# A change to a kernel

A Trainium2 kernel in raw Bass. Each change is traced through the code before it is run; then its result is given, and at the end why.

## The inputs

From the reference program:

~~~python
kernel_name = 'mk_conv_preact_d2_conv_nchw512_r2_31fa46'
~~~

The reference program's inputs, by name, type and shape:

~~~text
x: float32 [8, 256, 32, 32]
L0_conv_w_sta: float32 [128, 256, 1, 1]
L0_conv_b_sta: float32 [128]
L0_conv_w_cv1: float32 [256, 512, 1, 1]
L0_conv_b_cv1: float32 [256]
L0_conv_w_cv2: float32 [256, 512, 1, 1]
L0_conv_b_cv2: float32 [256]
L0_conv_w_cvend: float32 [256, 512, 1, 1]
L0_conv_b_cvend: float32 [256]
L0_conv_w_dwh: float32 [512, 1, 1, 3]
L0_conv_b_dwh: float32 [512]
L0_conv_w_dwv: float32 [512, 1, 3, 1]
L0_conv_b_dwv: float32 [512]
L0_conv_w_ddwh: float32 [512, 1, 1, 3]
L0_conv_b_ddwh: float32 [512]
L0_conv_w_ddwv: float32 [512, 1, 3, 1]
L0_conv_b_ddwv: float32 [512]
L0_conv_w_c1: float32 [512, 512, 1, 1]
L0_conv_b_c1: float32 [512]
L1_conv_w1: float32 [256, 256]
L1_conv_w2: float32 [256, 256]
~~~

## The kernel

This version passes the check below. Parts that the changes do not touch are left out, as marked.

~~~python
# ... lines 1 to 3 stand in the diff
F32 = mybir.dt.float32
F32R = mybir.dt.float32r
# ... lines 6 to 12 stand in the diff
CT = C // P
H = W = 32
N = H * W
HALF = 512
C4 = 512
KT = C4 // P
LEVELS = 3
# ... lines 20 to 31 stand in the diff
        self.sem, self.per, self.credit = sem, per, credit
    def at(self, image, k):
        return image * self.per + k + self.credit
class Steps:
    def __init__(self, eng, counted, image, k=0):
        self.eng, self.counted, self.image, self.k = eng, counted, image, k
    def did(self, ins):
        self.k += 1
        ins.then_inc(self.counted.sem, 1)
    def wait(self):
        self.eng.wait_ge(self.counted.sem, self.counted.at(self.image, self.k))
MIX = 8
def wait(eng, sig, image, k):
    eng.wait_ge(sig.sem, sig.at(image, k))
def image2d(ap):
    return ap.rearrange("p (h w) -> p h w", w=W)
class Chain:
    def __init__(self, ctx, nc):
        def sb(name, shape):
            return ctx.enter_context(nc.sbuf_tensor(name, shape, F32))
# ... lines 52 to 54 left out
        self.wide = sb("wide", [P, LEVELS + 1, N])
        self.pairs = sb("pairs", [P, H, WP])
        self.tall = sb("tall", [P, H + 4, W])
        self.work_a = sb("work_a", [P, (H + 2) * W])
        self.work_b = sb("work_b", [P, N])
        self.loaded = counted("loaded", 16)
        self.zeroed = counted("zeroed", LEVELS)
        self.done = counted("done", MIX * LEVELS)
        self.summed = counted("summed", 6 * LEVELS)
        self.turned = counted("turned", LEVELS)
# ... lines 65 to 67 left out
        self.borders = ctx.enter_context(nc.semaphore("chain_borders"))
        self.gate = ctx.enter_context(nc.semaphore("chain_gate"))
        self.n_borders = 2 + 2
    def borrow(self, ctx):
        def sb(name, shape):
            return ctx.enter_context(self.nc.sbuf_tensor(name, shape, F32))
        self.zero = sb("zero", [P, H, WP])
        self.tall_sum = sb("tall_sum", [P, H + 4, W])
        self.sum_a = sb("sum_a", [P, (H + 2) * W])
        self.sum_b = sb("sum_b", [P, H, W])
# ... lines 78 to 85 left out
    def zero_first(self, act):
        wait(act, self.loaded, 0, 16)
        self.zero_level(0)
    def zero_next(self, act, level):
        wait(act, self.done, 0, MIX * level)
        act.sem_inc(self.gate, 1)
        self.zero_level(level)
    def zero_level(self, level):
        self.nc.scalar.copy(self.zero[:, :, 2:2 + W], self.inner(level)).then_inc(self.zeroed.sem, 1)
    def turned_hi(self, act, i, level, slot, hi):
        wait(act, self.turned, i, level + 1)
        self.nc.scalar.copy(hi, slot).then_inc(self.hi_done.sem, 1)
# ... lines 98 to 116 stand in the diff
        own.did(self.nc.gpsimd.tensor_tensor(out, in0, in1, ALU.add))
    def sum_rows(self):
        return self.sum_a[:, :].rearrange("p (h w) -> p h w", w=W)
    def maxima(self, dve, i, level, *steps):
        src, pairs, tall = self.inner(level), self.pairs, self.tall
        m4, four = image2d(self.work_b[:, :]), image2d(self.work_a[:, 0:N])
        mv = self.work_a[:, :].rearrange("p (h w) -> p h w", w=W)
        for step in steps or range(MIX - 1):
            own = Steps(dve, self.done, i, MIX * level + step)
            if step == 0:
                wait(dve, self.loaded, i, 16)
# ... lines 128 to 140 left out
    def row_maxima(self, dve, i, level):
        self.maxima(dve, i, level, *range(4))
    def column_maxima(self, dve, i, level):
        self.maxima(dve, i, level, *range(4, MIX - 1))
    def larger(self, own, out, in0, in1, first=False):
# ... lines 146 to 148 left out
    def mixture(self, dve, i, level, sums):
        own = Steps(dve, self.done, i, MIX * level + MIX - 1)
# ... lines 151 to 154 left out
    def mixture_of_sums(self, dve, level):
        wait(dve, self.summed, 0, 6 * (level + 1))
        self.mixture(dve, 0, level, self.sum_b[:, :, :])
# ... lines 158 to 160 left out
class Pooled:
    ORDER = (0, 2, 1, 3)
    def __init__(self, ctx, nc, levels, chain):
        self.nc, self.chain = nc, chain
        self.second = ctx.enter_context(nc.sbuf_tensor("pooled", [P, N], F32))
        self.shared = ctx.enter_context(nc.sbuf_tensor("q_all", [P, KT, N], F32R))
# ... lines 167 to 173 stand in the diff
    def load_second(self, sp, i):
        sp.dma_start(self.second[:, :], self.levels[i, :, 2]).then_inc(self.second_in.sem, 16)
    def load_others(self, sp, i):
        sp.dma_start(self.shared[:, 2:4].bitcast(F32), self.levels[i, :, 1:LEVELS + 1:2]).then_inc(self.others_in.sem, 16)
    def hi(self, k):
        return {0: self.other[:, 2], 1: self.shared[:, 0], 2: self.other[:, 0], 3: self.shared[:, 1]}[k]
    def lo(self, k):
        return {0: self.other[:, 3], 1: self.shared[:, 2], 2: self.other[:, 1], 3: self.shared[:, 3]}[k]
    def raw(self, k):
        if k == 0:
            return self.chain.inner(0)
        return image2d(self.second[:, :] if k == 2 else self.lo(k).bitcast(F32))
    def split_hi(self, act, i, n):
        k = self.ORDER[n]
        wait(act, {0: self.chain.loaded, 2: self.second_in}.get(k, self.others_in), i, 16)
        self.nc.scalar.copy(image2d(self.hi(k)), self.raw(k)).then_inc(self.hi_done.sem, 1)
    def split_lo(self, dve, i, n):
        k = self.ORDER[n]
# ... lines 192 to 213 stand in the diff
        spread = sb("spread", [P, B * CT])
        rstd = sb("rstd", [P, B * CT])
        shift = sb("shift", [P, B * CT])
        ps = ctx.enter_context(nc.psum_tensor("ps_a", [P, 2, N], F32))
# ... lines 218 to 224 stand in the diff
        dev_done = sem("a_dev_done")
        var_done = sem("a_var_done")
        eps_done = sem("a_eps_done")
# ... lines 228 to 230 left out
        split_done, low_done = sem("a_split_done"), sem("a_low_done")
        xn_done = sem("a_xn_done")
        sta_done = sem("a_sta_done")
        stem_done = sem("a_stem_done")
        max_done = sem("a_max_done")
        box_ready = sem("a_box_ready")
        stored = pooled.stored
        block = ctx.enter_context(nc.Block())
        x_v = x.rearrange("b (t p) h w -> b p t (h w)", p=P)
        group = B // 2
        def of_group(g):
            return slice(g * group * CT, (g + 1) * group * CT)
        def rows(k):
            return w[k].rearrange("(t p) o -> p t o", p=P)
        @block.sync
        def _(sp):
# ... lines 247 to 266 stand in the diff
                     (keep["columns"][:, :], w["columns"]), (keep["ident"][:, :], consts["ident"])]
            for dst, src in loads:
                act.dma_start(dst, src).then_inc(sta_in, 16)
# ... lines 270 to 293 stand in the diff
                pe.wait_ge(mv_done, (g + 1) * group * CT)
                nc.tensor.matmul(ps_mean[:, of_group(g)], keep["group"][:, :], mv[:, of_group(g), 0],
                                 start=True, stop=True).then_inc(mean_done, 1)
                pe.wait_ge(dev_done, 3 * (g + 1))
                nc.tensor.matmul(ps_var[:, of_group(g)], keep["group"][:, :], spread[:, of_group(g)],
                                 start=True, stop=True).then_inc(var_done, 1)
            def convolve(n, u):
                pe.wait_ge(xn_done, CT * n + CT)
                pe.wait_ge(stem_done, n + 1)
                for h in range(2):
                    for k in range(CT):
                        last = nc.tensor.matmul(ps[:, u, h * HALF:(h + 1) * HALF], w_sta[:, k, :],
# ... lines 306 to 318 left out
        def _(pool):
            nc.gpsimd.memset(keep["minus_half"][:, :], -0.5).then_inc(rstd_done, 1)
            chain.set_sum_borders()
            pool.wait_ge(rstd_done, 1)
            def inverse_deviations(g):
                pool.wait_ge(eps_done, g + 1)
                nc.gpsimd.tensor_tensor(rstd[:, of_group(g)], spread[:, of_group(g)], keep["minus_half"][:, of_group(g)],
                                        ALU.pow).then_inc(rstd_done, 1)
# ... lines 327 to 338 stand in the diff
            def take_stats(i):
                dve.wait_ge(x_in[i], 16)
                for t in range(CT):
                    for h in range(2):
                        nc.vector.bn_stats(stats[:, i, t, h, :], x_all[:, i, t, h * HALF:(h + 1) * HALF]).then_inc(stats_done, 1)
            def deviations(g):
                part = of_group(g)
                dve.wait_ge(stats_done, (g + 1) * group * CT * 2)
# ... lines 347 to 357 left out
                nc.vector.tensor_scalar(spread[:, part], ps_var[:, part], 1e-5, None, ALU.add).then_inc(eps_done, 1)
            def shifts(g):
                part = of_group(g)
                dve.wait_ge(rstd_done, g + 2)
                nc.vector.scalar_tensor_tensor(shift[:, part], ps_mean[:, part], -1.0, rstd[:, part], ALU.mult, ALU.mult).then_inc(shift_done, 1)
                dve.wait_ge(shift_done, g + 1)
            def normalise(n):
                u = n % 2
                dve.wait_ge(sta_done, n + 1)
                for t in range(CT):
                    at = n * CT + t
                    nc.vector.tensor_scalar(xn[:, u, t], x_all[:, n, t], rstd[:, at:at + 1], shift[:, at:at + 1],
# ... lines 370 to 376 stand in the diff
            deviations(0)
            take_stats(group)
            shifts(0)
            normalise(0)
            normalise(1)
            for i in range(group + 1, B):
                take_stats(i)
                if i - group + 1 < group:
                    normalise(i - group + 1)
            deviations(1)
            maximum(0)
# ... lines 388 to 400 stand in the diff
    for part in (hi, lo):
        if part is lo:
            pe.wait_ge(*lo_ready)
        for k in range(N // P):
            first, end = max(rows * k - 2, 0), min(rows * k + rows + 2, H)
            for b in range(first // bank, (end - 1) // bank + 1):
                r0, r1 = max(first, b * bank), min(end, (b + 1) * bank)
                c0 = (r0 - (rows * k - 2)) * W
                last = nc.tensor.matmul(out[:, r0 * W:r1 * W], part[:, k * P:(k + 1) * P],
                                        box[:, c0:c0 + (r1 - r0) * W], start=(b not in started),
# ... lines 411 to 643 stand in the diff
    keep = {k: ctx.enter_context(nc.sbuf_tensor("k_" + k, v, F32)) for k, v in shapes.items()}
    at = 0
    for k, n in COLUMNS.items():
        keep[k] = keep["columns"][:, at:at + n]
        at += n
    keep["taps"] = keep["taps"].rearrange("p (s t k) -> p s t k", s=STAGES, t=KT)
    keep["b_taps"] = keep["b_taps"].rearrange("p (s t) -> p s t", s=STAGES)
    for k, (tiles, cols) in SPLIT.items():
        for part in ("_hi", "_lo"):
            keep[k + part] = ctx.enter_context(nc.sbuf_tensor("k_" + k + part, [P, tiles, cols], F32R))
    return keep
def constants():
    import numpy as np
    ident = np.eye(P, dtype=np.float32)
    group = np.kron(np.eye(P // GROUP), np.full((GROUP, GROUP), 1.0 / GROUP)).astype(np.float32)
# ... lines 659 to 661 left out
def columns(inputs):
    import numpy as np
    def tiles(a):
        return a.reshape(-1, P).T
    cols = [tiles(inputs["L0_conv_b_" + k]) for k in ("sta", "cv1", "cv2", "cvend", "c1")]
# ... lines 667 to 669 left out
    return np.ascontiguousarray(np.concatenate(cols, axis=1))
TILES = N // P
# ... lines 672 to 674 left out
def phase_c(nc, x, out, keep, levels, box, chain, pooled):
    with ExitStack() as ctx:
        def sb(name, shape, dt=F32):
            return ctx.enter_context(nc.sbuf_tensor(name, shape, dt))
# ... lines 679 to 683 left out
        f_all = sb("f_all", [P, KT, N], F32R)
        q_all = pooled.shared
        pooled.other = f_all
# ... lines 687 to 697 left out
        minus_max = sb("c_minus_max", [P, TILES])
# ... lines 699 to 709 left out
        ps_ot = ctx.enter_context(nc.psum_tensor("ps_ot", [P, HALF], F32))
        x_loaded = signal("x_loaded", 16)
        stored = signal("stored", 16)
# ... lines 713 to 718 left out
        c1 = signal("c1", KT)
# ... lines 720 to 722 left out
        cvend = signal("cvend", CT)
# ... lines 724 to 739 left out
        turned = signal("turned", TILES, credit=TILES)
# ... lines 741 to 802 left out
        def _(sp):
            def load_chain(i):
                sp.dma_start(chain.wide[:, 0], levels[i]).then_inc(chain.loaded.sem, 16)
            def step(i, conv, attn, chained):
                if chained:
                    wait(sp, cv, i, 2 * CT)
                    load_chain(i + 1)
                    if attn:
                        wait(sp, turned, i - 1, TILES)
                    pooled.load_second(sp, i + 1)
                if attn:
                    wait(sp, result, i - 1, TILES)
                    sp.dma_start(out_v[i - 1], x1[:, :, :]).then_inc(stored.sem, 16)
                    wait(sp, stored, i - 1, 16)
                if conv:
                    sp.dma_start(x1[:, :, :], x_v[i]).then_inc(x_loaded.sem, 16)
# ... lines 819 to 826 stand in the diff
            def step(i, conv, attn, chained):
                if attn:
                    wait(pool, norm, i - 1, 4)
                    nc.gpsimd.tensor_tensor(rstd[:, :], spread[:, :], keep["minus_half"][:, 0:CT], ALU.pow).then_inc(rstd_done.sem, 1)
            steps(pool, step)
        @block.tensor
        def _(pe):
# ... lines 834 to 839 left out
            def step(i, conv, attn, chained):
# ... lines 841 to 853 left out
                        last = nc.tensor.transpose(slot[:, cols(m)], chain.wide[:, level, cols(m)], keep["ident"][:, :])
# ... lines 855 to 867 left out
                            last = nc.tensor.matmul(slot[:, h * HALF:(h + 1) * HALF], keep["cv1"][:, k, cols(m)], rows,
                                                    start=(k == 0), stop=(k == KT - 1))
# ... lines 870 to 925 left out
                def turn(t):
                    wait(pe, prob_done, i - 1, t + 1)
                    slot = claim("t", t)
                    for m in range(N // P):
                        last = nc.tensor.transpose(slot[:, cols(m)], prob[:, cols(m)], keep["ident"][:, :])
                    last.then_inc(turned.sem, 1)
# ... lines 932 to 943 left out
                        last = nc.tensor.transpose(ps_ot[:, cols(d)], mixed[:, t % 2, cols(d)], keep["ident"][:, :])
                    last.then_inc(back.sem, 1)
                def group_sums(rhs, ps, sig):
                    nc.tensor.matmul(ps[:, 0:CT], keep["group"][:, :], rhs, start=True, stop=True).then_inc(sig.sem, 1)
# ... lines 948 to 1008 left out
                        product_split("c1", m, "c1", tiles_of(a_hi), tiles_of(a_lo), c1, ORDER, when(a_hi_done), when(a_lo_done))
# ... lines 1010 to 1024 left out
        def _(act):
            def step(i, conv, attn, chained):
# ... lines 1027 to 1038 left out
                def exponent(t):
                    wait(act, maxed, i - 1, t + 1)
                    if t:
                        wait(act, turned, i - 1, t)
                    else:
                        wait(act, pooled.lo_done, i - 1, 2)
                    nc.scalar.activation(prob[:, :], slots_of["s", t][:, :], ACT.Exp, bias=minus_max[:, t:t + 1],
                                         accum_out=row_sum[:, t:t + 1]).then_inc(prob_done.sem, 1)
# ... lines 1047 to 1136 left out
                if chained:
                    wait(act, c1, i, KT)
                    pooled.split_hi(act, i + 1, 0)
                    pooled.split_hi(act, i + 1, 1)
                if conv:
                    for m in range(CT):
                        wait(act, cvend, i, m + 1)
                        nc.scalar.activation(a[:, m], slots_of["ce", m][:, :], ACT.Silu, bias=keep["b_cvend"][:, m:m + 1]).then_inc(ended.sem, 1)
                        if chained and m == 0:
                            level_hi(2)
                            pooled.split_hi(act, i + 1, 2)
# ... lines 1148 to 1155 stand in the diff
            def step(i, conv, attn, chained):
                def outer_taps(n):
# ... lines 1158 to 1174 left out
                def maximum(t):
                    wait(dve, scores, i - 1, t + 1)
                    nc.vector.tensor_reduce(minus_max[:, t:t + 1], slots_of["s", t][:, :], AX, ALU.max, negate=True).then_inc(maxed.sem, 1)
# ... lines 1178 to 1193 left out
                    nc.vector.scalar_tensor_tensor(y[:, m], slots_of["c1", m][:, :], keep["b_c1"][:, m:m + 1], y[:, m],
                                                   ALU.add, ALU.mult).then_inc(gated.sem, 1)
# ... lines 1196 to 1333 left out
                if conv:
                    add_l0(1)
                    wait(dve, bn, i, 4)
                    dve.sem_inc(stats_gate, 1)
# ... lines 1338 to 1342 left out
def program(nc, x, w, consts, levels, out):
    with ExitStack() as ctx:
        keep = kept_tensors(ctx, nc)
        chain = Chain(ctx, nc)
        pooled = Pooled(ctx, nc, levels, chain)
        box = ctx.enter_context(nc.sbuf_tensor("box", [P, 8 * W], F32R))
# ... lines 1349 to 1362 stand in the diff
    for k in ("w1", "w2"):
        arrays["w_" + k] = np.ascontiguousarray(inputs["L1_conv_" + k].T)
    for k, v in constants().items():
        arrays["const_" + k] = v
    aps = {k: nc.dram_tensor("in_" + k, v.shape, F32, kind="ExternalInput").ap() for k, v in arrays.items()}
    levels = nc.dram_tensor("levels", ((LEVELS + 1) * B, P, N), F32, kind="Internal").ap()
# ... lines 1369 to 1371 left out
    consts = {k[6:]: v for k, v in aps.items() if k.startswith("const_")}
# ... lines 1373 to 1375 left out
~~~

## The check

Each version is built for the chip and then run in the instruction-level simulator with its race detector on. The run must end, and the outputs must be finite and agree with the reference within bounds. A version can fail by a data race, a semaphore race, a deadlock, NaN or inf, wrong values, a read of memory that it has not written, or a refusal by the build. The simulator fills memory that was never written with NaN and refuses most reads of bytes that still belong to an earlier tile. The race detector takes semaphore waits and drains, with what follows from them, as order. Queue order serves between TensorE's matmuls and transposes, except in the row-tile case below; on another engine it does not order a compute instruction's write after an earlier compute instruction's read, whatever the distance. It also counts as data races, when nothing orders them, two engines on one PSUM bank and 32-partition quadrant, reads included; two matmuls from different row tiles of one tiling mode into one bank and quadrant; and two Pool instructions in which different Q7 cores both read or both write the same 16 partitions, the cores being counted from each operand's start partition. A wait on an engine's compute instruction covers its earlier compute instructions. Most reads of SBUF or PSUM bytes last written under another tensor's name are refused, padding included.

## Change 1, to the kernel above

~~~diff
--- before.py
+++ after.py
@@ -1,3 +1,4 @@
+import math
 import concourse.bass as bass
 from concourse import mybir
 from contextlib import ExitStack
@@ -6,7 +7,6 @@
 ALU = mybir.AluOpType
 ACT = mybir.ActivationFunctionType
 AX = mybir.AxisListType.X
-RMAX = bass.bass_isa.ReduceOp.max
 P = 128
 B = 8
 C = 256
@@ -20,12 +20,14 @@
 WP = W + 4
 GROUP = C // 32
 T_POOL = 0.9
+EPS = 1e-6
 K2 = 25
 LOWEST = -3.4028235e38
 STAGES = 4
 COLUMNS = {"b_sta": 1, "b_cv1": CT, "b_cv2": CT, "b_cvend": CT, "b_c1": KT,
            "taps": STAGES * KT * 3, "b_taps": STAGES * KT}
 SPLIT = {"w1": (CT, C), "w2": (CT, C), "cvend": (KT, C), "c1": (KT, C4), "cv2": (KT, C)}
+STAGED = {"w1": (0, 1, 0, 512), "w2": (0, 1, 512, 1024), "cvend": (1, 2, 0, 1024), "c1": (2, 4, 0, 1024), "cv2": (4, 5, 0, 1024)}
 EXP_LN, SILU = "natural_log_exp_and_others", "silu_and_others"
 class Signal:
     def __init__(self, sem, per, credit=0):
@@ -98,19 +100,23 @@
     def turned_lo(self, dve, i, level, slot, hi, lo):
         wait(dve, self.hi_done, i, level + 1)
         self.nc.vector.tensor_tensor(lo, slot, hi.bitcast(F32), ALU.subtract).then_inc(self.lo_done.sem, 1)
-    def box_sums_start(self, pool, i, level):
-        wait(pool, self.zeroed, i, 1 + level)
-        own = Steps(pool, self.summed, i, 6 * level)
+    def box_sum_step(self, pool, i, level, step):
+        if step == 0:
+            wait(pool, self.zeroed, i, 1 + level)
+        own = Steps(pool, self.summed, i, 6 * level + step)
         sa = self.sum_a[:, :].rearrange("p (h w) -> p h w", w=WP - 2)
-        self.add(own, sa, self.zero[:, :, 0:WP - 2], self.zero[:, :, 1:WP - 1], first=True)
-        self.add(own, self.sum_b[:, :, :], sa[:, :, 0:W], sa[:, :, 2:W + 2])
-        self.add(own, self.tall_sum[:, 2:H + 2], self.sum_b[:, :, :], self.zero[:, :, 4:WP])
-        self.add(own, self.sum_rows(), self.tall_sum[:, 0:H + 2], self.tall_sum[:, 1:H + 3])
-    def box_sums_end(self, pool, i, level):
-        own = Steps(pool, self.summed, i, 6 * level + 4)
-        sv = self.sum_rows()
-        self.add(own, self.sum_b[:, :, :], sv[:, 0:H], sv[:, 2:H + 2])
-        self.add(own, self.sum_b[:, :, :], self.sum_b[:, :, :], self.tall_sum[:, 4:H + 4])
+        sv, tall, zero = self.sum_rows(), self.tall_sum, self.zero
+        sums = self.sum_b[:, :, :]
+        out, in0, in1 = ((sa, zero[:, :, 0:WP - 2], zero[:, :, 1:WP - 1]),
+                         (sums, sa[:, :, 0:W], sa[:, :, 2:W + 2]),
+                         (tall[:, 2:H + 2], sums, zero[:, :, 4:WP]),
+                         (sv, tall[:, 0:H + 2], tall[:, 1:H + 3]),
+                         (sums, sv[:, 0:H], sv[:, 2:H + 2]),
+                         (sums, sums, tall[:, 4:H + 4]))[step]
+        self.add(own, out, in0, in1, first=step == 0)
+    def box_sums(self, pool, i, level):
+        for step in range(6):
+            self.box_sum_step(pool, i, level, step)
     def add(self, own, out, in0, in1, first=False):
         if not first:
             own.wait()
@@ -167,7 +173,7 @@
         self.other = None
         self.second_in = Signal(ctx.enter_context(nc.semaphore("pooled_second_in")), 16)
         self.others_in = Signal(ctx.enter_context(nc.semaphore("pooled_others_in")), 16)
-        self.stored = [ctx.enter_context(nc.semaphore(f"stored{u}")) for u in range(2)]
+        self.stored = [ctx.enter_context(nc.semaphore(f"stored{n}")) for n in range(B)]
         self.hi_done = Signal(ctx.enter_context(nc.semaphore("pooled_hi")), KT)
         self.lo_done = Signal(ctx.enter_context(nc.semaphore("pooled_lo")), KT)
         self.levels = levels.rearrange("(l b) p n -> b p l n", b=B)
@@ -192,22 +198,20 @@
         wait(dve, self.hi_done, i, n + 1)
         self.nc.vector.tensor_tensor(image2d(self.lo(k)), self.raw(k), image2d(self.hi(k)).bitcast(F32),
                                      ALU.subtract).then_inc(self.lo_done.sem, 1)
-def phase_a(nc, x, w, consts, keep, levels, rmc, box, chain, pooled):
+def phase_a(nc, x, w, consts, keep, levels, x_all, rmc, box, chain, pooled):
     with ExitStack() as ctx:
         def sb(name, shape, dt=F32):
             return ctx.enter_context(nc.sbuf_tensor(name, shape, dt))
         def sem(name):
             return ctx.enter_context(nc.semaphore(name))
-        x_all = sb("x_all", [P, B, CT, N])
         xn = sb("xn", [P, 2, CT, N])
         w_sta = sb("w_sta", [P, CT, P])
         box_raw = sb("box_raw", [P, 8 * W])
-        stem = (pooled.second, chain.work_b)
-        raw, at = {}, 0
-        space = x_all[:, 0:3].rearrange("p b t n -> p (b t n)")
-        for k, (tiles, cols) in SPLIT.items():
-            raw[k] = space[:, at:at + tiles * cols].rearrange("p (t o) -> p t o", t=tiles)
-            at += tiles * cols
+        raw = {}
+        for k, (first, end, lo, hi) in STAGED.items():
+            raw[k] = x_all[:, first:end, 1, lo:hi]
+        def flat(tile, k):
+            return tile[:, :, :].rearrange("p (n t) o -> p n (t o)", n=STAGED[k][1] - STAGED[k][0])
         stats = sb("stats", [P, B, CT, 2, 6])
         mv = sb("mv", [P, B * CT, 2])
         dev = sb("dev", [P, B * CT])
@@ -218,7 +222,8 @@
         ps_mean = ctx.enter_context(nc.psum_tensor("ps_mean", [P, HALF], F32))
         ps_var = ctx.enter_context(nc.psum_tensor("ps_var", [P, HALF], F32))
         x_in = [sem(f"a_x_in{i}") for i in range(B)]
-        sta_in, weights_in, box_in = sem("a_sta_in"), sem("a_weights_in"), sem("a_box_in")
+        sta_in, cv1_in, box_in = sem("a_sta_in"), sem("a_cv1_in"), sem("a_box_in")
+        weights_in = {k: sem(f"a_{k}_in") for k in SPLIT}
         stats_done = sem("a_stats_done")
         mv_done = sem("a_mv_done")
         mean_done = sem("a_mean_done")
@@ -247,20 +252,18 @@
             for i in range(B):
                 sp.dma_start(x_all[:, i], x_v[i]).then_inc(x_in[i], 16)
             sp.dma_start(box_raw[:, :], consts["box"]).then_inc(box_in, 16)
-            sp.dma_start(keep["cv1"][:, :, :], rows("cv1")).then_inc(weights_in, 16)
-            sp.wait_ge(xn_done, 3 * CT)
+            sp.dma_start(keep["cv1"][:, :, :], rows("cv1")).then_inc(cv1_in, 16)
             for k in SPLIT:
-                sp.dma_start(raw[k], rows(k)).then_inc(weights_in, 16)
-            def store(n, u):
+                sp.wait_ge(xn_done, STAGED[k][1] * CT)
+                n = STAGED[k][1] - STAGED[k][0]
+                for j in range(n):
+                    sp.dma_start(raw[k][:, j].rearrange("p (t o) -> p t o", o=SPLIT[k][1]),
+                                 w[k].rearrange("(n t p) o -> n p t o", p=P, n=n)[j]).then_inc(weights_in[k], 16)
+            for n in range(B):
                 sp.wait_ge(stem_done, n + 3)
-                sp.dma_start(levels[n], stem[u][:, :]).then_inc(stored[u], 16)
-            store(0, 0)
-            store(1, 1)
-            sp.wait_ge(stored[0], 16)
-            sp.dma_start(chain.wide[:, 0], levels[0]).then_inc(chain.loaded.sem, 16)
-            with sp.Fori(1, B // 2) as pair:
-                for u in range(2):
-                    store(pair * 2 + u, u)
+                if n == 0:
+                    sp.dma_start(chain.wide[:, 0], x_all[:, 0, 0]).then_inc(chain.loaded.sem, 16)
+                sp.dma_start(levels[n], x_all[:, n, 0]).then_inc(stored[n], 16)
         @block.scalar
         def _(act):
             loads = [(keep["group"][:, :], consts["group"]), (w_sta[:, :, :], rows("sta")),
@@ -270,24 +273,30 @@
             nc.scalar.preload_act_table_set(SILU)
             act.wait_ge(sta_in, 16 * len(loads))
             act.sem_inc(stem_done, 2)
-            def silu(n, u):
+            def silu(n):
                 act.wait_ge(sta_done, n + 3)
-                if u is not n:
-                    act.wait_ge(max_done, n - 1)
-                nc.scalar.activation(stem[u][:, :], ps[:, u], ACT.Silu, bias=keep["b_sta"]).then_inc(stem_done, 1)
-            silu(0, 0)
-            silu(1, 1)
-            act.wait_ge(weights_in, 16 * (1 + len(SPLIT)))
+                nc.scalar.activation(x_all[:, n, 0], ps[:, n % 2], ACT.Silu, bias=keep["b_sta"]).then_inc(stem_done, 1)
+            def split(k):
+                act.wait_ge(weights_in[k], 16 * (STAGED[k][1] - STAGED[k][0]))
+                nc.scalar.copy(flat(keep[k + "_hi"], k), raw[k]).then_inc(split_done, 1)
+            for n in range(3):
+                silu(n)
+            act.wait_ge(chain.borders, chain.n_borders)
+            chain.zero_first(act)
+            silu(3)
+            act.wait_ge(cv1_in, 16)
             for k in range(1, KT):
                 nc.scalar.mul(keep["cv1"][:, k], keep["cv1"][:, k], T_POOL ** k).then_inc(scaled_done, 1)
-            for k in SPLIT:
-                nc.scalar.copy(keep[k + "_hi"][:, :, :], raw[k]).then_inc(split_done, 1)
-            act.wait_ge(chain.borders, chain.n_borders)
-            chain.zero_first(act)
-            with act.Fori(1, B // 2) as pair:
-                for u in range(2):
-                    act.wait_ge(stored[u], pair * 16)
-                    silu(pair * 2 + u, u)
+            split("w1")
+            split("w2")
+            silu(4)
+            split("cvend")
+            silu(5)
+            split("c1")
+            silu(6)
+            split("cv2")
+            chain.zero_next(act, 1)
+            silu(7)
         @block.tensor
         def _(pe):
             def statistics(g):
@@ -327,12 +336,12 @@
             def low_parts(names):
                 for k in names:
                     pool.wait_ge(split_done, list(SPLIT).index(k) + 1)
-                    nc.gpsimd.tensor_tensor(keep[k + "_lo"][:, :, :], raw[k], keep[k + "_hi"][:, :, :].bitcast(F32),
+                    nc.gpsimd.tensor_tensor(flat(keep[k + "_lo"], k), raw[k], flat(keep[k + "_hi"], k).bitcast(F32),
                                             ALU.subtract).then_inc(low_done, 1)
             inverse_deviations(0)
+            inverse_deviations(1)
+            chain.box_sums(pool, 0, 0)
             low_parts(("w1", "w2"))
-            inverse_deviations(1)
-            chain.box_sums_start(pool, 0, 0)
             low_parts(("cvend", "c1", "cv2"))
         @block.vector
         def _(dve):
@@ -370,7 +379,7 @@
                                             ALU.mult, ALU.add).then_inc(xn_done, 1)
             def maximum(n):
                 dve.wait_ge(stem_done, n + 3)
-                nc.vector.reduce_max(rmc[:, n:n + 1], stem[n % 2][:, :], AX).then_inc(max_done, 1)
+                nc.vector.reduce_max(rmc[:, n:n + 1], x_all[:, n, 0], AX).then_inc(max_done, 1)
             chain.set_max_borders()
             for i in range(group):
                 take_stats(i)
@@ -388,13 +397,18 @@
             shifts(1)
             normalise(group)
             maximum(1)
+            first_maxima = ((0, 1, 2), (3, 4), (5, 6))
             for n in range(group + 1, B):
                 maximum(n - 3)
                 normalise(n)
+                chain.maxima(dve, 0, 0, *first_maxima[n - group - 1])
             dve.wait_ge(box_in, 16)
             nc.vector.tensor_copy(box[:, :], box_raw[:, :]).then_inc(box_ready, 1)
-            for n in range(B - 3, B):
-                maximum(n)
+            maximum(B - 3)
+            chain.mixture_of_sums(dve, 0)
+            maximum(B - 2)
+            chain.maxima(dve, 0, 1, 0, 1, 2)
+            maximum(B - 1)
 def box_sum(nc, pe, box, out, hi, lo, lo_ready):
     rows, bank = P // W, HALF // W
     started = set()
@@ -411,233 +425,208 @@
                                         stop=(part is lo and k == N // P - 1), skip_group_check=True)
                 started.add(b)
     return last
-def phase_b(nc, keep, levels, rmc, box, chain, pooled):
+def phase_b(nc, keep, levels, x_all, rmc, box, chain, pooled):
     with ExitStack() as ctx:
         def sb(name, shape, dt=F32):
             return ctx.enter_context(nc.sbuf_tensor(name, shape, dt))
         def sem(name):
             return ctx.enter_context(nc.semaphore("b_" + name))
-        y_in = sb("y_in", [P, 2, N])
-        e = sb("e", [P, 2, N])
-        ey = sb("ey", [P, 2, N])
+        total = LEVELS * B
+        y = [x_all[:, n, 0] for n in range(B)]
+        e, ey, r = ([x_all[:, k + u, 1] for u in range(2)] for k in (0, 2, 4))
+        newton = x_all[:, 6, 1]
         e_hi = sb("e_hi", [P, 2, N], F32R)
         e_lo = sb("e_lo", [P, 2, N], F32R)
         ey_hi = sb("ey_hi", [P, 2, N], F32R)
         ey_lo = sb("ey_lo", [P, 2, N], F32R)
-        r = sb("r", [P, 2, N])
-        newton = sb("newton", [P, 2, N])
-        y_out = sb("y_out", [P, 2, N])
-        tile_max = sb("tile_max", [P, 1])
-        batch_max = sb("batch_max", [P, 1])
+        tile_max = sb("tile_max", [P, LEVELS])
+        batch_max = sb("batch_max", [P, LEVELS])
         minus_max = sb("minus_max", [P, 1])
-        eps = sb("eps", [P, 1])
-        ps_t = ctx.enter_context(nc.psum_tensor("ps_t", [P, 2, N], F32))
-        ps_e = ctx.enter_context(nc.psum_tensor("ps_e", [P, N], F32))
+        eps_shift = sb("eps_shift", [P, 1])
+        eps = sb("eps", [P, LEVELS])
+        ps_t = ctx.enter_context(nc.psum_tensor("ps_t", [P, N], F32))
+        ps_e = ctx.enter_context(nc.psum_tensor("ps_e", [P, 2, N], F32))
         ps_ey = ctx.enter_context(nc.psum_tensor("ps_ey", [P, N], F32))
-        loaded = [sem(f"loaded{u}") for u in range(2)]
         turned = sem("turned")
         exp_done, e_hi_done, e_lo_done = sem("exp_done"), sem("e_hi_done"), sem("e_lo_done")
         ey_done, ey_hi_done, ey_lo_done = sem("ey_done"), sem("ey_hi_done"), sem("ey_lo_done")
         sum_e_done, sum_ey_done = sem("sum_e_done"), sem("sum_ey_done")
-        r_done, newton_done, y_done = sem("r_done"), sem("newton_done"), sem("y_done")
-        col_max_done, tile_max_done = sem("col_max_done"), sem("tile_max_done")
-        batch_max_done, minus_max_done = sem("batch_max_done"), sem("minus_max_done")
-        eps_set, gate = sem("eps_set"), sem("gate")
+        log_done, r_done = sem("log_done"), sem("r_done")
+        residual_done, newton_done, y_done = sem("residual_done"), sem("newton_done"), sem("y_done")
+        tile_max_done, spread_done, batch_max_done = sem("tile_max_done"), sem("spread_done"), sem("batch_max_done")
+        shifts_done, eps_set = sem("shifts_done"), sem("eps_set")
         stored = pooled.stored
         block = ctx.enter_context(nc.Block())
-        def images(eng, head, step, tail, unroll_final=False):
-            def level_of(level, final):
-                def one(h, u, m=None):
-                    step(level, level * (B // 2) + h, h, u, m, behind=m != 0, ahead=2 if m is None else min(2, B - 1 - m), final=final)
-                head(level, final)
-                if final and unroll_final:
-                    for m in range(B):
-                        one(m // 2, m % 2, m)
-                else:
-                    one(0, 0, 0)
-                    with eng.Fori(0, B // 2 - 2) as h:
-                        one(h, 1)
-                        one(h + 1, 0)
-                    for m in range(B - 3, B):
-                        one(m // 2, m % 2, m)
-                tail(level, level * (B // 2) + B // 2, final)
-            with eng.Fori(0, LEVELS - 1) as level:
-                level_of(level, False)
-            level_of(LEVELS - 1, True)
+        def level_starts(s):
+            return s >= 0 and s % B == 0
         @block.sync
         def _(sp):
-            def load(q, u):
-                n = q * 2 + u
-                sp.wait_ge(turned, n + 1)
-                sp.wait_ge(stored[u], q * 16 + 16)
-                sp.dma_start(y_in[:, u], levels[n]).then_inc(loaded[u], 16)
-            def store(q, u):
-                n = q * 2 + u
-                sp.wait_ge(y_done, n + 3)
-                sp.dma_start(levels[n + B], y_out[:, u]).then_inc(stored[u], 16)
-            def head(level, final):
-                for u in range(2):
-                    load(level * (B // 2) + 1, u)
-                if final:
+            for m in range(total):
+                sp.wait_ge(y_done, m + 1)
+                sp.dma_start(levels[m + B], y[m % B]).then_inc(stored[m % B], 16)
+                if m == B + 1:
+                    sp.wait_ge(stored[0], 16 * 3)
                     pooled.load_second(sp, 0)
-            def step(level, q, h, u, m, behind, ahead, final):
-                if m is None or m < (B - 4 if final else B - 2):
-                    load(q + 2, u)
-                if final and m == 3:
-                    sp.wait_ge(stored[0], 16 * ((B // 2) * LEVELS + 1))
+                if m == 2 * B + 1:
+                    sp.wait_ge(stored[0], 16 * 4)
                     pooled.load_others(sp, 0)
-                if behind:
-                    store(q - 1 + u, 1 - u)
-            for u in range(2):
-                load(0, u)
-            images(sp, head, step, lambda level, q, final: store(q - 1, 1), unroll_final=True)
         @block.tensor
         def _(pe):
-            def turn(q, u):
-                n = q * 2 + u
-                pe.wait_ge(loaded[u], q * 16 + 16)
-                pe.wait_ge(ey_done, n + 1)
+            def turn(m):
+                if m >= B:
+                    pe.wait_ge(y_done, m - B + 1)
+                if m:
+                    pe.wait_ge(ey_done, m)
                 for k in range(N // P):
-                    last = nc.tensor.transpose(ps_t[:, u, k * P:(k + 1) * P], y_in[:, u, k * P:(k + 1) * P], keep["ident"][:, :])
+                    cols = slice(k * P, (k + 1) * P)
+                    last = nc.tensor.transpose(ps_t[:, cols], y[m % B][:, cols], keep["ident"][:, :])
                 last.then_inc(turned, 1)
-            def sum_e(q, u):
-                n = q * 2 + u
-                pe.wait_ge(e_hi_done, n + 1)
-                pe.wait_ge(newton_done, n * 2 + 1)
-                box_sum(nc, pe, box, ps_e, e_hi[:, u], e_lo[:, u], (e_lo_done, n + 1)).then_inc(sum_e_done, 1)
-            def sum_ey(q, u):
-                n = q * 2 + u
-                pe.wait_ge(ey_hi_done, n + 1)
-                pe.wait_ge(y_done, n + 2)
-                box_sum(nc, pe, box, ps_ey, ey_hi[:, u], ey_lo[:, u], (ey_lo_done, n + 3)).then_inc(sum_ey_done, 1)
-            def head(level, final):
-                for u in range(2):
-                    turn(level * (B // 2), u)
-            def step(level, q, h, u, m, behind, ahead, final):
-                sum_e(q, u)
-                if ahead == 2:
-                    turn(q + 1, u)
-                if behind:
-                    sum_ey(q - 1 + u, 1 - u)
-            pe.sem_inc(turned, 2)
-            pe.sem_inc(sum_ey_done, 2)
-            images(pe, head, step, lambda level, q, final: sum_ey(q - 1, 1))
+            def sum_e(m):
+                pe.wait_ge(e_hi_done, m + 1)
+                if m > 1:
+                    pe.wait_ge(newton_done, m - 1)
+                box_sum(nc, pe, box, ps_e[:, m % 2], e_hi[:, m % 2], e_lo[:, m % 2], (e_lo_done, m + 1)).then_inc(sum_e_done, 1)
+            def sum_ey(m):
+                pe.wait_ge(ey_hi_done, m + 1)
+                if m:
+                    pe.wait_ge(y_done, m)
+                box_sum(nc, pe, box, ps_ey, ey_hi[:, m % 2], ey_lo[:, m % 2], (ey_lo_done, m + 1)).then_inc(sum_ey_done, 1)
+            def spread_max(level):
+                pe.wait_ge(tile_max_done, level + 1)
+                nc.tensor.matmul(ps_e[:, 1, 0:P], tile_max[:, level:level + 1].to_broadcast([P, P]), keep["ident"][:, :],
+                                 start=True, stop=True).then_inc(spread_done, 1)
+            spread_max(0)
+            for s in range(-2, total):
+                if s and level_starts(s):
+                    spread_max(s // B)
+                if s >= 0:
+                    sum_ey(s)
+                if s + 2 < total:
+                    turn(s + 2)
+                if 0 <= s + 1 < total:
+                    if level_starts(s) or s == -1:
+                        pe.wait_ge(batch_max_done, max(s, 0) // B + 1)
+                    sum_e(s + 1)
         @block.scalar
         def _(act):
-            def exponent(q, u):
-                n = q * 2 + u
-                act.wait_ge(turned, n + 3)
-                nc.scalar.activation(e[:, u], ps_t[:, u], ACT.Exp, bias=minus_max[:, 0:1]).then_inc(exp_done, 1)
-                act.wait_ge(exp_done, n + 1)
-                nc.scalar.copy(e_hi[:, u], e[:, u]).then_inc(e_hi_done, 1)
-            def product_hi(q, u):
-                n = q * 2 + u
-                act.wait_ge(ey_done, n + 3)
-                act.wait_ge(sum_ey_done, n + 1)
-                nc.scalar.copy(ey_hi[:, u], ey[:, u]).then_inc(ey_hi_done, 1)
-            def estimate(q, u):
-                n = q * 2 + u
-                act.wait_ge(sum_e_done, n + 1)
-                nc.scalar.activation(r[:, u], ps_e[:, :], ACT.Ln, bias=eps[:, 0:1]).then_inc(r_done, 1)
-                act.wait_ge(r_done, n * 2 + 1)
-                nc.scalar.activation(r[:, u], r[:, u], ACT.Exp, scale=-1.0).then_inc(r_done, 1)
-            def head(level, final):
+            def exponent(m):
+                u = m % 2
+                act.wait_ge(turned, m + 1)
+                if m > 1:
+                    act.wait_ge(e_lo_done, m - 1)
+                    act.wait_ge(sum_e_done, m - 1)
+                nc.scalar.activation(e[u], ps_t[:, :], ACT.Exp, bias=minus_max[:, 0:1]).then_inc(exp_done, 1)
+                act.wait_ge(exp_done, m + 1)
+                nc.scalar.copy(e_hi[:, u], e[u]).then_inc(e_hi_done, 1)
+            def product_hi(m):
+                act.wait_ge(ey_done, m + 1)
+                if m > 1:
+                    act.wait_ge(sum_ey_done, m - 1)
+                nc.scalar.copy(ey_hi[:, m % 2], ey[m % 2]).then_inc(ey_hi_done, 1)
+            def estimate(m):
+                u = m % 2
+                act.wait_ge(sum_e_done, m + 1)
+                if m > 1:
+                    act.wait_ge(newton_done, m - 1)
+                nc.scalar.activation(r[u], ps_e[:, u], ACT.Ln, bias=eps[:, m // B:m // B + 1]).then_inc(log_done, 1)
+                act.wait_ge(log_done, m + 1)
+                nc.scalar.activation(r[u], r[u], ACT.Exp, scale=-1.0).then_inc(r_done, 1)
+            def set_eps(level):
                 act.wait_ge(batch_max_done, level + 1)
-                nc.scalar.mul(minus_max[:, :], batch_max[:, :], -1.0).then_inc(minus_max_done, 1)
-                act.wait_ge(minus_max_done, level + 1)
-                exponent(level * (B // 2), 0)
-                exponent(level * (B // 2), 1)
-                product_hi(level * (B // 2), 0)
-            def step(level, q, h, u, m, behind, ahead, final):
-                estimate(q, u)
-                if ahead == 2:
-                    exponent(q + 1, u)
-                if ahead:
-                    product_hi(q + u, 1 - u)
-                if m == B - 2 and not final:
-                    chain.zero_next(act, level + 1)
+                nc.scalar.activation(eps[:, level:level + 1], batch_max[:, level:level + 1], ACT.Exp,
+                                     bias=eps_shift[:, 0:1]).then_inc(eps_set, 1)
+                act.wait_ge(eps_set, level + 1)
             nc.scalar.preload_act_table_set(EXP_LN)
-            act.wait_ge(eps_set, 1)
-            images(act, head, step, lambda level, q, final: None)
+            act.wait_ge(shifts_done, 2)
+            for s in range(-2, total):
+                first = level_starts(s)
+                if s >= 0 and not first:
+                    estimate(s)
+                if 0 <= s + 1 < total:
+                    product_hi(s + 1)
+                if s + 2 < total:
+                    exponent(s + 2)
+                if first:
+                    set_eps(s // B)
+                    estimate(s)
+                if s == 8:
+                    chain.zero_next(act, 2)
         @block.gpsimd
         def _(pool):
-            def e_low(q, u):
-                pool.wait_ge(e_hi_done, q * 2 + u + 1)
-                nc.gpsimd.tensor_tensor(e_lo[:, u], e[:, u], e_hi[:, u].bitcast(F32), ALU.subtract).then_inc(e_lo_done, 1)
-            def product_low(q, u):
-                pool.wait_ge(ey_hi_done, q * 2 + u + 1)
-                nc.gpsimd.tensor_tensor(ey_lo[:, u], ey[:, u], ey_hi[:, u].bitcast(F32), ALU.subtract).then_inc(ey_lo_done, 1)
-            def head(level, final):
-                pool.wait_ge(tile_max_done, level + 1)
-                pool.sem_inc(gate, 1)
-                nc.gpsimd.partition_all_reduce(batch_max[:, :], tile_max[:, :], P, RMAX).then_inc(batch_max_done, 1)
-                e_low(level * (B // 2), 0)
-                e_low(level * (B // 2), 1)
-                product_low(level * (B // 2), 0)
-            def step(level, q, h, u, m, behind, ahead, final):
-                if ahead == 2:
-                    e_low(q + 1, u)
-                if ahead:
-                    product_low(q + u, 1 - u)
-                if m == 0:
-                    chain.box_sums_end(pool, 0, level)
-                if m == B - 2 and not final:
-                    chain.box_sums_start(pool, 0, level + 1)
-            pool.sem_inc(ey_lo_done, 2)
-            nc.gpsimd.memset(eps[:, :], 1e-6).then_inc(eps_set, 1)
-            images(pool, head, step, lambda level, q, final: None)
+            def e_low(m):
+                u = m % 2
+                pool.wait_ge(e_hi_done, m + 1)
+                nc.gpsimd.tensor_tensor(e_lo[:, u], e[u], e_hi[:, u].bitcast(F32), ALU.subtract).then_inc(e_lo_done, 1)
+            def product_low(m):
+                u = m % 2
+                pool.wait_ge(ey_hi_done, m + 1)
+                nc.gpsimd.tensor_tensor(ey_lo[:, u], ey[u], ey_hi[:, u].bitcast(F32), ALU.subtract).then_inc(ey_lo_done, 1)
+            for s in range(-2, total):
+                if 0 <= s + 1 < total:
+                    product_low(s + 1)
+                if s + 2 < total:
+                    e_low(s + 2)
+                for level, begin in ((1, 0), (2, 9)):
+                    if begin <= s < begin + 6:
+                        chain.box_sum_step(pool, 0, level, s - begin)
         @block.vector
         def _(dve):
-            def product(q, u):
-                n = q * 2 + u
-                dve.wait_ge(exp_done, n + 1)
-                dve.wait_ge(ey_lo_done, n + 1)
-                nc.vector.tensor_tensor(ey[:, u], ps_t[:, u], e[:, u], ALU.mult).then_inc(ey_done, 1)
-            def residual(q, u):
-                n = q * 2 + u
-                dve.wait_ge(r_done, n * 2 + 2)
-                dve.wait_ge(y_done, n + 1)
-                nc.vector.scalar_tensor_tensor(newton[:, u], ps_e[:, :], 1e-6, r[:, u], ALU.add, ALU.mult).then_inc(newton_done, 1)
-            def improve(q, u):
-                n = q * 2 + u
-                dve.wait_ge(newton_done, n * 2 + 3)
-                nc.vector.scalar_tensor_tensor(newton[:, u], newton[:, u], 2.0, r[:, u], ALU.subtract, ALU.mult).then_inc(newton_done, 1)
-            def divide(q, u):
-                n = q * 2 + u
-                dve.wait_ge(newton_done, n * 2 + 4)
-                dve.wait_ge(sum_ey_done, n + 3)
-                dve.wait_ge(stored[u], q * 16 + 16 * (B // 2))
-                nc.vector.scalar_tensor_tensor(y_out[:, u], newton[:, u], -1.0, ps_ey[:, :], ALU.mult, ALU.mult).then_inc(y_done, 1)
-            def maximum(q, h, u):
-                dve.wait_ge(y_done, q * 2 + u + 3)
-                nc.vector.reduce_max(rmc[:, bass.ds(h * 2 + u, 1)], y_out[:, u], AX).then_inc(col_max_done, 1)
-            def head(level, final):
-                dve.wait_ge(col_max_done, level * B + 1)
-                nc.vector.reduce_max(tile_max[:, :], rmc[:, :], AX).then_inc(tile_max_done, 1)
-                product(level * (B // 2), 0)
-                chain.row_maxima(dve, 0, level)
-            def step(level, q, h, u, m, behind, ahead, final):
-                residual(q, u)
-                if ahead:
-                    product(q + u, 1 - u)
-                if behind:
-                    divide(q - 1 + u, 1 - u)
-                improve(q, u)
-                if m == 0:
-                    chain.column_maxima(dve, 0, level)
-                if behind and not final:
-                    maximum(q - 1 + u, h - 1 + u, 1 - u)
-                if m == B - 3:
-                    chain.mixture_of_sums(dve, level)
-            def tail(level, q, final):
-                divide(q - 1, 1)
-                if not final:
-                    maximum(q - 1, B // 2 - 1, 1)
-            dve.sem_inc(ey_done, 2)
-            dve.sem_inc(newton_done, 2)
-            dve.sem_inc(y_done, 2)
-            dve.sem_inc(col_max_done, 1)
-            images(dve, head, step, tail)
+            def product(m):
+                u = m % 2
+                dve.wait_ge(exp_done, m + 1)
+                if m > 1:
+                    dve.wait_ge(ey_lo_done, m - 1)
+                nc.vector.tensor_tensor(ey[u], ps_t[:, :], e[u], ALU.mult).then_inc(ey_done, 1)
+            def residual(m):
+                u = m % 2
+                dve.wait_ge(r_done, m + 1)
+                nc.vector.scalar_tensor_tensor(ps_e[:, u], ps_e[:, u], eps[:, m // B:m // B + 1], r[u], ALU.add, ALU.mult).then_inc(residual_done, 1)
+            def improve(m):
+                u = m % 2
+                dve.wait_ge(residual_done, m + 1)
+                if m:
+                    dve.wait_ge(y_done, m)
+                nc.vector.scalar_tensor_tensor(newton, ps_e[:, u], 2.0, r[u], ALU.subtract, ALU.mult).then_inc(newton_done, 1)
+            def divide(m):
+                n = m % B
+                dve.wait_ge(newton_done, m + 1)
+                dve.wait_ge(sum_ey_done, m + 1)
+                dve.wait_ge(stored[n], 16 * (m // B + 1))
+                if m < total - B:
+                    nc.vector.tensor_tensor_reduce(y[n], newton, ps_ey[:, :], -1.0, LOWEST, ALU.mult, ALU.max,
+                                                   rmc[:, n:n + 1]).then_inc(y_done, 1)
+                else:
+                    nc.vector.scalar_tensor_tensor(y[n], newton, -1.0, ps_ey[:, :], ALU.mult, ALU.mult).then_inc(y_done, 1)
+            def reduce_tile(level):
+                nc.vector.reduce_max(tile_max[:, level:level + 1], rmc[:, :], AX).then_inc(tile_max_done, 1)
+            def reduce_batch(level):
+                dve.wait_ge(spread_done, level + 1)
+                nc.vector.reduce_max(batch_max[:, level:level + 1], ps_e[:, 1, 0:P], AX).then_inc(batch_max_done, 1)
+            reduce_tile(0)
+            reduce_batch(0)
+            dve.wait_ge(batch_max_done, 1)
+            nc.vector.tensor_scalar(minus_max[:, :], batch_max[:, 0:1], -1.0, None, ALU.mult).then_inc(shifts_done, 1)
+            nc.vector.tensor_scalar(eps_shift[:, :], batch_max[:, 0:1], -1.0, math.log(EPS), ALU.mult, ALU.add).then_inc(shifts_done, 1)
+            for s in range(-1, total):
+                if s and level_starts(s):
+                    dve.wait_ge(y_done, s)
+                    reduce_tile(s // B)
+                if s + 1 < total:
+                    product(s + 1)
+                if s and level_starts(s):
+                    reduce_batch(s // B)
+                if s >= 0:
+                    residual(s)
+                    improve(s)
+                    divide(s)
+                if 0 <= s < 4:
+                    chain.maxima(dve, 0, 1, s + 3)
+                if s == 7:
+                    chain.mixture_of_sums(dve, 1)
+                if 9 <= s < 9 + MIX - 1:
+                    chain.maxima(dve, 0, 2, s - 9)
+                if s == 17:
+                    chain.mixture_of_sums(dve, 2)
 def kept_tensors(ctx, nc):
     shapes = {"ident": [P, P], "group": [P, P], "cv1": [P, KT, C],
               "columns": [P, sum(COLUMNS.values())], "minus_half": [P, B * CT]}
@@ -819,8 +808,8 @@
                 if chained:
                     wait(sp, c1, i, KT)
                     pooled.load_others(sp, i + 1)
-            for u in range(2):
-                sp.wait_ge(pooled.stored[u], 16 * (B // 2) * (LEVELS + 1))
+            for n in range(B):
+                sp.wait_ge(pooled.stored[n], 16 * (LEVELS + 1))
             steps(sp, step)
         @block.gpsimd
         def _(pool):
@@ -1148,8 +1137,8 @@
                             pooled.split_hi(act, i + 1, 3)
             for n in range(KT):
                 pooled.split_hi(act, 0, n)
-            for u in range(2):
-                act.wait_ge(pooled.stored[u], 16 * (B // 2) * (LEVELS + 1))
+            for n in range(B):
+                act.wait_ge(pooled.stored[n], 16 * (LEVELS + 1))
             steps(act, step)
         @block.vector
         def _(dve):
@@ -1349,14 +1338,16 @@
         with ExitStack() as stem_and_levels:
             chain.borrow(stem_and_levels)
             rmc = stem_and_levels.enter_context(nc.sbuf_tensor("rmc", [P, B], F32))
-            phase_a(nc, x, w, consts, keep, levels, rmc, box, chain, pooled)
-            phase_b(nc, keep, levels, rmc, box, chain, pooled)
+            x_all = stem_and_levels.enter_context(nc.sbuf_tensor("x_all", [P, B, CT, N], F32))
+            phase_a(nc, x, w, consts, keep, levels, x_all, rmc, box, chain, pooled)
+            phase_b(nc, keep, levels, x_all, rmc, box, chain, pooled)
         phase_c(nc, x, out, keep, levels, box, chain, pooled)
 def kernel(**inputs):
     import numpy as np
     import concourse.bacc as bacc
     from concourse.bass_utils import run_bass_kernel_spmd
-    nc = bacc.Bacc("TRN2", target_bir_lowering=False, num_devices=1)
+    nc = bacc.Bacc("TRN2", target_bir_lowering=False, num_devices=1,
+                   dynamic_dma_scratch_size=8192)
     arrays = {"x": np.ascontiguousarray(inputs["x"]), "columns": columns(inputs)}
     for k in ("sta", "cv1", "cv2", "cvend", "c1"):
         arrays["w_" + k] = np.ascontiguousarray(inputs["L0_conv_w_" + k][:, :, 0, 0].T)
~~~

### Trace

1. The diff, hunk by hunk.
 - Imports `math`; drops `RMAX`; adds `EPS` and `STAGED`.
 - Box sums become `box_sum_step` and `box_sums`.
 - `stored` grows from 2 to 8 semaphores.
 - phase_a: `x_all` comes from outside, the stem goes to `x_all[:, n, 0]`, raw weights go to `x_all[:, a:b, 1, lo:hi]`, each weight gets its own semaphore, SP's and ACT's image loops are unrolled, and first maxima and the mixture move in.
 - phase_b: fully unrolled, state kept in `x_all`; `ps_t` has 2 banks, `ps_e` 4, `ps_ey` 2; the batch maximum goes through a matmul; eps is rescaled; `tensor_tensor_reduce` is new.
 - phase_c: waits on eight `stored` semaphores.
 - program: `x_all` is allocated outside, with DMA scratch 8192.

2. Staged weights. w1 is (CT=2, C=256), 512 floats, image 0 columns 0 to 512. w2 is image 0, 512 to 1024. cvend is 4*256=1024, image 1. c1 is 2*512=1024, but STAGED gives images 2 to 4, two images of 1024, so 2048 floats. SPLIT c1 is (KT, C4) with KT=4: 4*512=2048, and the match holds. cvend (4,256)=1024 and cv2 (4,256)=1024 in image 4 also match. For c1 the DRAM view "(n t p) o -> n p t o" with n=2 gives tile index n*2+t, and `flat` splits (n t) alike.

3. Is x tile 1 of those images dead when the weights land? SP waits `xn_done >= STAGED[k][1]*CT`: 2 for w1, 4 for cvend, 8 for c1, 10 for cv2. `normalise(n)` increments once per t, in order 0 to 7. The statistics read x earlier on DVE, and the xn wait covers earlier DVE instructions. This closes.

4. Does the silu write into `x_all[:, n, 0]` meet readers of x? `silu(n)` waits `sta_done >= n+3`, and the first convolve waits `xn_done >= CT*n+CT`, so normalise(n) is over. The credit is visible in `normalise`, which waits `sta_done >= n+1` (2 credits for n<2). PSUM reuse: convolve waits `stem_done >= n+1`, with credit 2 from ACT. This closes.

5. SP's order in phase_a: the weight waits reach normalise(4) before the stores. DVE's normalise does not wait for stores or for ACT's splits. ACT: silu(0..2), zero_first, silu(3), cv1, split w1, w2, silu(4), cvend, silu(5), c1. From ACT, PE needs stem_done only. normalise(4) needs sta_done >= 5, which is convolve(2), needing stem_done >= 3, silu(0). zero_first waits chain.loaded = 16, issued by SP in the store loop after cv2's wait xn_done >= 10, normalise(4). normalise(4) precedes on DVE: maximum(0), shifts(1), normalise(4). No cycle: silu(2) needs only xn_done 6.

6. DVE continues: maximum(1); n=5: maximum(2), normalise(5), maxima steps 0 to 2, where step 0 waits loaded. normalise(5) needs sta_done >= 6, convolve(3), stem_done >= 4, silu(1). n=6: maximum(3) needs silu(3), which follows zero_first, which needs `loaded` and borders. n=7: maximum(4) needs silu(4), after split w2; w2 is loaded. Next normalise(7) needs convolve(5), stem_done >= 6. silu(5) follows split cvend. All are served.

7. mixture_of_sums(0) waits `summed >= 6` from Pool: inverse_deviations(0), (1), box_sums(0,0). inverse_deviations(1) needs eps_done from deviations(1), before maximum(0) on DVE. Box sums wait `zeroed >= 1`. DVE's earlier work needs nothing from low_parts, so this closes. ACT `zero_next(1)` waits `done >= MIX*1 = 8`, the mixture of level 0 on DVE, after maximum(5). silu(7) comes after it on ACT, and maximum(7) after the mixture. maximum(6) needs silu(6), which precedes zero_next. This closes.

8. `zero_level(1)` overwrites `zero` while Pool's level-0 sums must be over: done >= 8 covers the mixture, which waits summed >= 6. The level-1 `maxima(dve, 0, 1, 0, 1, 2)` reads inner(1), written by the level-0 mixture; left-out lines wait on `own`, as before. Step 3 of level 1 is at s=0, up to step 6 at s=3. Level-1 box sums run at s=0..5, mixture at s=7. Level 2: zero_next at s=8 waits done 16. This closes.

9. Is `levels[n]` in `stored[n]` ordered against rewriting `y[n]`? `divide` waits `stored[n] >= 16*(m//B+1)`. Level m//B=0 needs 16, the phase_a store. Each store is issued after the preceding divide's y_done, so increments on one semaphore are serial. Image 0's `chain.wide` load also reads `x_all[:,0,0]`; divide(0) overwrites it. DVE's own maxima waited loaded >= 16, so it is ordered.

10. phase_b buffers over `x_all[:, 0..6, 1]`: low_parts on Pool read raw in images 0 to 4. Phase B begins after the Block end of phase A, a barrier as for the former sb reuse. e uses 0,1; ey 2,3; r 4,5; newton 6. Image 5 and 6's tile 1 hold x, dead.

11. turn(m) writes ps_t after `ey_done >= m`, product(m-1), which waited exp_done >= m, so ACT's read is over. y[m%8] is read by turn(m), overwritten by divide(m), ordered through exp and product. exponent(m) writes e[u], last read by e_low(m-2) (wait e_lo_done >= m-1) and product(m-2), whose ey_done >= m stands behind turn(m). e_hi needs sum_e(m-2): waited.

12. product(m) writes ey[u]: readers product_hi(m-2) and product_low(m-2), covered by ey_lo_done >= m-1. product_hi(m) writes ey_hi, read by sum_ey(m-2): waited; product_low(m-2) read it too, covered since sum_ey waits ey_lo. e_low(m) writes e_lo, which sum_e(m-2) read: exponent(m) waited sum_e_done >= m-1 before e_hi_done. product_low(m): likewise through ey_hi_done.

13. ps_e[:,u]: sum_e(m) waits newton_done >= m-1, improve(m-2). estimate(m) reads, r_done then residual writes in place. r[u] rewritten waits newton_done >= m-1. improve reads ps_e after residual_done. newton is single: improve waits y_done >= m. sum_ey(m) waits y_done >= m. Two DVE, ACT or PE touches of one bank are all chained.

14. Level start s=8. spread_max(1) writes ps_e[:,1] bank 2, last used by m=7: PE waits tile_max_done >= 2, on DVE after y_done 8. reduce_batch reads after spread_done. sum_e(9) then writes ps_e[:,1] after batch_max_done >= 2. PE at s=7 issued sum_e(8) into ps_e[:,0]. At s=-1, PE waits batch_max_done 1, then sum_e(0); sum_e(1) waits at s=0 as well. The matmul with to_broadcast stationary gives out[i,j]=tile_max[j]; fp32 is legal.

15. Deadlock at s=8: DVE does divide(7), reduce_tile, product(9), reduce_batch, residual(8). product(9) needs exponent(9), issued by ACT at s=7, needing turn(9) at PE s=7, needing y_done >= 2 and ey_done >= 9, product(8). Fine. ACT at s=8: product_hi(9), then exponent(10), needing turn(10) at PE s=8, after spread_max and sum_ey(8). sum_ey(8) needs ey_lo and y_done 8. ACT then set_eps(1), estimate(8). PE's sum_ey(8) needs no estimate. Closed.

16. Numerics. minus_max is fixed from level 0, and eps_L = EPS*exp(max_L - max_0), consistent algebraically with exp(y-max_L). Pooled maxima cannot exceed much. At m=0, `eps` in residual: r_done implies eps_set. `rmc` in tensor_tensor_reduce: out = (newton*ps_ey)*-1, max. LOWEST as seed, reduced max over the scaled product; that needs the scale applied before the reduction, the usual signature. rmc has one writer chain; reduce_tile waits y_done >= s.

17. rmc at level 0: reduce_tile(0) reads phase A's maxima after the block. EXP_LN holds Exp and Ln. ps_e writes by DVE are fp32, legal. scalar_tensor_tensor in residual has one tensor input from PSUM, and each divide form has too.

18. Pooled loads: load_second(0) reads l=2 at image 0, levels[16], written by m=8, whose store makes stored[0] 32 for m=0 and 48 for m=8. The wait 16*3 matches; level 3 is m=16, 64, issued before m==17. The destination `pooled.second` is no longer the stem. `q_all` is likewise free.

19. Space: phase A holds x_all 64 KiB as before; phase B adds x_all's 64 KiB and removes y_in, e, ey, r, newton, y_out, 6*8=48 KiB, leaving e_hi to ey_lo 32 KiB. That sum stays below phase A's xn 16 plus x_all plus the rest, by up to 15 KiB more: phase B 96 against phase A about 64+16+1+1+1.5. The kept total cannot be formed wholly: keep is about ident .5, group .5, cv1 4, splits 2*(2+2+4+8+4)=40, second 4, q_all 16, box 1, chain wide 16, pairs 4.5, tall 4.5, work_a 4.25, work_b 4, zero 4.5, tall_sum 4.5, sum_a 4.25, sum_b 4, about 121 KiB. With 96 that is 217 KiB; with 8 KiB scratch, usable is 216 KiB if active is 224.

20. In bytes: keep ident 512, group 512, cv1 4096, columns (2+2+2+4+1=11, taps 48, b_taps 16, 75 floats) 300, minus_half 64, splits 40960: 46444. Chain: wide 16384, pairs 4608, tall 36*32*4=4608, work_a 4352, work_b 4096: 34048. Pooled 4096+16384=20480. Box 1024. Borrowed: zero 4608, tall_sum 4608, sum_a 4352, sum_b 4096: 17664, rmc 32. Sum 119692. Phase B: 65536+32768+about 44=98348. Total 218040. 216 KiB is about 221,000 bytes, so roughly 3,000 bytes remain; lines 52 to 54 are unseen. This explains the 8192 scratch, and fits.

21. Forecast: each access pair examined has a wait. The riskiest new one is `ps_e[:, 1]` shared by the spread matmul and sum_e, closed by `pe.wait_ge(batch_max_done, ...)`. Residual doubt lies in the thin space margin and in `tensor_tensor_reduce`. A pass is expected.

Verdict before the run: it passes the check (chance of passing: 77 in 100).

### Result

The version failed with a data race.

~~~text
RaceCondition: Single-core race (core 0)
WRITE(f_all) without proper synchronization with prior op READ(x_all) that updates stored4 to 64, but this WRITE only waited on stored4 >= 48. The prior op is SDMA packets on HWDGE queue of SP (qSPDynamicHW) engines 0,1,2,3,4,5,6,7,8,9,10,11,12,13,14,15 (#47 on engine 0).
Prior Instruction I-450 :  SP DMACopy wait:S[b_y_done]>=21 out=[dt.float32@levels_set+3670016:[[1024, 128], [1, 1024]]] in=[dt.float32@x_all_set+8192:[[16384, 128], [1, 1024]]] queue=qSPDynamicHW mode=Copy oob_is_err=True cce_op=AluOpType.bypass single_packet=False ant_dge_precooked=True  update:S[stored4]+=16
Current Instruction I-5354 : ACT TensorCopy wait:S[chain_loaded]>=16 out=[dt.float32r@f_all_set+2048:[[4096, 128], [1, 1024]]] in=[dt.float32@wide_set:[[4096, 128], [1, 1024]]]  update:S[pooled_hi]++1
~~~

## Trying a fix

The earlier operation is SP's store for `m == 20`: it waits `b_y_done` at 21, reads `x_all[:, 4, 0]` (offset 8192), writes `levels[28]` and raises `stored4` to 64. The later one is ACT's `split_hi(act, 0, 0)`, copying `wide` into `other[:, 2]` of `f_all`. `divide(20)` waited only for 16 * (20//8 + 1) = 48, for the previous store, and the end of the block does not wait for this DMA of SP. Phase_c issues the four splits before its loop over `stored`. The change made the stores read `x_all`, whose bytes `f_all` takes over; the message shows the overlap. ACT has to see 64 on each semaphore before its first split. SP already waits first, and DVE's `split_lo` follows `hi_done`, so swapping ACT's loops supplies this.

~~~diff
--- before.py
+++ after.py
@@ -1136,8 +1136,8 @@
                             pooled.split_hi(act, i + 1, 2)
                             pooled.split_hi(act, i + 1, 3)
+            for n in range(B):
+                act.wait_ge(pooled.stored[n], 16 * (LEVELS + 1))
             for n in range(KT):
                 pooled.split_hi(act, 0, n)
-            for n in range(B):
-                act.wait_ge(pooled.stored[n], 16 * (LEVELS + 1))
             steps(act, step)
         @block.vector
~~~

Each semaphore receives one store in phase_a and three in phase_b, so 64 is reached without any work of phase_c and no deadlock arises. Every store has then finished reading `x_all` before ACT writes `f_all`, and DVE's low parts inherit that order through `hi_done`. No space is added. The remaining risk is an unseen early write in phase_c on another engine, or wrong values that the race hid. Chance of passing: 86 in 100.

The patched version passed the check.

The run confirms that ACT's waits for 64, placed before its four splits, remove the reported race, and no second fault showed; the patched version was not run on a chip. The patch cures the fault and keeps the change whole. It gives up any overlap of those splits with the last stores, even for the two that write `q_all`. Waits at the end of phase_b would also serve.

## Why change 1 failed

By the Trainium skill's page on DMA, only the full semaphore count shows that a transfer is over; on a chip, a store that lagged could therefore send overwritten bytes, which was not run. Before the change, phase_b stored from `y_out`. Counted from the start of the borrowed tensors it began at byte 17696 + 73728 = 91424, against 50464 for `x_all[:, 4, 0]` now, so `f_all` likely missed it.

The trace in hindsight. No step visited phase_c's start. Step 1 listed "phase_c waits on eight `stored` semaphores" and no later step asked what ACT issues before them.

Step 9 closed the stores only against the next `divide`. The last eight, m = 16 to 23, have no later divide, and phase_b never waits for all of them.

Step 10 used the Block end as a barrier for Pool's reads of `raw`, and nothing in the results contradicts that use. It does not carry over to SP's DMAs. Phase A's stores into phase B are safe because `divide` waits `stored[n]`, not because of the Block.

Step 19 says that phase B's sum stays below phase A's, but its own figures, 96 KiB against about 84 KiB, say the opposite. Its rough 217 KiB was corrected by step 20 to 218040 bytes, about 213 KiB.

To carry over. When a change makes a scoped SBUF tensor the source of DMA stores, follow the last stores past the end of the scope. For stores that SP issues, as here, have every engine's first compute write to a tensor reusing those bytes come after a wait for their full semaphore count.
